# A change to a kernel

A Trainium2 kernel in raw Bass. Each change is traced through the code before it is run; then its result is given, and at the end why.

## The inputs

From the reference program:

~~~python
kernel_name = 'mk_macaron_d2_jaxref_r8_3435a4'
~~~

The reference program's inputs, by name, type and shape:

~~~text
L0_attn_x: float32 [16, 256, 128]
L0_attn_wq: float32 [128, 1024]
L0_attn_wk_down: float32 [128, 64]
L0_attn_wv_down: float32 [128, 64]
L0_attn_wk_up: float32 [32, 128]
L0_attn_wv_up: float32 [32, 128]
L0_attn_wo: float32 [1024, 128]
L0_ffn_router_w: float32 [8, 128]
L0_ffn_expert_fc: float32 [8, 128, 512]
L0_ffn_expert_proj: float32 [8, 128, 512]
L1_attn_Wq: float32 [128, 128]
L1_attn_Wk: float32 [128, 32]
L1_attn_Wv: float32 [128, 32]
L1_attn_Wo: float32 [128, 128]
L1_ffn_router_w: float32 [32, 128]
L1_ffn_router_bias: float32 [32]
L1_ffn_gate_w: float32 [32, 128, 128]
L1_ffn_up_w: float32 [32, 128, 128]
L1_ffn_down_w: float32 [32, 128, 128]
L1_ffn_sgate_w: float32 [512, 128]
L1_ffn_sup_w: float32 [512, 128]
L1_ffn_sdown_w: float32 [128, 512]
~~~

## The kernel

This version passes the check below. Parts that the changes do not touch are left out, as marked.

~~~python
import numpy as np
import concourse.bass as bass
from concourse import mybir
from contextlib import ExitStack
F32, F16, BF16, I32, U32 = (mybir.dt.float32, mybir.dt.float16, mybir.dt.bfloat16, mybir.dt.int32,
                            mybir.dt.uint32)
ALU = mybir.AluOpType
ACT = mybir.ActivationFunctionType
AX = mybir.AxisListType
P = 128
D = 128
TOKENS = 4096
NT = TOKENS // P
GT = 4
NG = NT // GT
# ... lines 16 to 21 left out
class Moe:
    def __init__(self, tag, E, K, J, H, parts):
        self.tag, self.E, self.K, self.J, self.H, self.parts = tag, E, K, J, H, parts
        self.tiles = NT // parts
        self.ET = E * self.tiles
        self.HC = H // P
        blocks = TOKENS * K // P // parts + E - 1
# ... lines 29 to 31 left out
        self.steps, self.blocks = self.part_steps * parts, self.part_blocks * parts
        self.YC = 0.5
        self.slot = [g % 4 for g in range(NG)] if K == 1 else [0, 1, 0, 1, 0, 1, 2, 3]
        self.turn = [self.slot[:g].count(u) for g, u in enumerate(self.slot)]
L0 = Moe("top1", E=8, K=1, J=2, H=512, parts=2)
L1 = Moe("top4", E=32, K=4, J=4, H=128, parts=2)
# ... lines 38 to 43 left out
ZERO_PIECES = {"top1": 2, "top4": 24}
PHASES = ["moe0", "attn0", "moe0", "moe1", "attn1", "moe1"]
class Signal:
    def __init__(self, sem):
        self.sem, self.base = sem, 0
    def at(self, n):
        return self.sem, n + self.base
# ... lines 51 to 67 left out
def build(nc, a, out, phases=None):
    phases = phases or PHASES
    ctx = ExitStack()
    with ctx:
        def sb(name, shape, dt):
            return ctx.enter_context(nc.sbuf_tensor(name, shape, dt))
        def signal(name):
            return Signal(ctx.enter_context(nc.semaphore(name)))
        X = sb("X", [P, NT * D], F32)
        XN = sb("XN", [P, NT * D], F32)
        XNH = XN[:, :].bitcast(F16)
        XT = sb("XT", [P, NG * 2 * GC], F16)
        FC = [sb(f"FC{i}", [P, L0.E * 512], F16) for i in range(2)]
        PJ = sb("PJ", [P, L0.E * 512], F32)
        WGU = sb("WGU", [P, 2, 2, L1.E * P], F16)
        WD = sb("WD", [P, L1.E * P], F32)
        SG = [sb(f"SG{i}", [P, SC * P], F16) for i in range(2)]
        SU = [sb(f"SU{i}", [P, SC * P], F16) for i in range(2)]
        SD = sb("SD", [P, SC * D], F32)
        RW = {L.tag: [sb(f"RW{L.tag}{i}", [P, L.E], F16) for i in range(2)] for L in (L0, L1)}
        BIAS = sb("BIAS", [P, L1.E], F32)
        IDH = sb("IDH", [P, P], F16)
        IDF = sb("IDF", [P, P], F32)
        TRI = sb("TRI", [P, P], F16)
        ONES = sb("ONES", [P, P], F16)
        IOTAE = sb("IOTAE", [P, L1.E], F32)
        IOTAB = sb("IOTAB", [P, 1], F32)
        STAT = sb("STAT", [P, NT, 6], F32)
        MEAN, VAR, TMPS, RSTD, ZSUM = (sb(n, [P, NT], F32) for n in ("MEAN", "VAR", "TMPS", "RSTD", "ZSUM"))
        HVAR = sb("HVAR", [P, NT], F32)
        HALFNEG = sb("HALFNEG", [P, NT], F32)
        M8 = sb("M8", [P, NT, 8], F32)
        I8 = sb("I8", [P, NT, 8], U32)
        IF = sb("IF", [P, NT, 8], F32)
        CNT = sb("CNT", [P, L1.E + 1], F32)
        NBE, BEND, ADJ, CMP = (sb(n, [P, L1.E], F32) for n in ("NBE", "BEND", "ADJ", "CMP"))
        SPARE = sb("SPARE", [P, 1], F32)
        BEX = sb("BEX", [P, 1], F32)
# ... lines 106 to 112 stand in the diff
        area_at = [0]
        def area(shape, dt, start=None):
            if start is not None:
                area_at[0] = start
            n = int(np.prod(shape))
            words = n if dt == F32 else -(-n // 2)
            v = AREA[:, area_at[0]:area_at[0] + words]
            area_at[0] += words
            assert area_at[0] <= AREA_WORDS
            v = v if dt == F32 else v.bitcast(dt)
            if len(shape) == 2:
                v = v.rearrange("p (a b) -> p a b", b=shape[1])
            if len(shape) == 3:
                v = v.rearrange("p (a b c) -> p a b c", b=shape[1], c=shape[2])
            return v
        LG = area([L1.E * NT], F32, 0)
# ... lines 129 to 152 left out
        VP0 = area([NT, KV * 65], F16)
# ... lines 154 to 192 left out
        for L in (L0, L1):
            L.xs = [nc.dram_tensor(f"slots_{L.tag}_{q}", [L.part_blocks * P, D], F32, kind="Internal").ap()
                    for q in range(L.parts)]
            L.ys = [nc.dram_tensor(f"results_{L.tag}_{q}", [L.part_blocks * P, D], F32, kind="Internal").ap()
                    for q in range(L.parts)]
# ... lines 198 to 200 left out
        zeros, filled = signal("zeros_ready"), {L.tag: signal("slots_zeroed_" + L.tag) for L in (L0, L1)}
        cst_step, consts = signal("constant_steps"), signal("constants_ready")
        written = signal("output_written")
        ln_stat, ln_step = (signal("ln_" + n) for n in ("statistics", "steps"))
# ... lines 205 to 207 left out
        logits, rt_step, rt_shift, rt_exp = (signal("logits"), signal("route_steps"), signal("route_shifted"),
                                             signal("route_exp"))
        rt_choice, rt_pos, rt_bex, rt_brow, rt_tab, rt_row = (signal(n) for n in (
# ... lines 211 to 216 left out
        bl_tr, bl_xhi, bl_xt, bl_up, bl_act, bl_h, bl_dn, bl_y, bl_st = (signal(n) for n in (
# ... lines 218 to 225 left out
        for name, (hi, lo), n in (("rw0", RW["top1"], L0.E), ("fc", FC, 4096), ("sg", SG, 512), ("su", SU, 512), ("rw1", RW["top4"], L1.E),
# ... lines 227 to 237 left out
        def setup_sync(sp):
# ... lines 239 to 241 left out
            for n, (src, hi, lo, m) in enumerate(splits):
# ... lines 243 to 245 left out
                if n == 2:
                    sp.wait_ge(*zeros.at(1))
                    for piece in range(ZERO_PIECES["top1"]):
                        zero_slots(sp, L0, piece)
# ... lines 250 to 253 left out
        def zero_slots(sp, L, piece):
            n = L.part_blocks * L.parts // 4 // ZERO_PIECES[L.tag]
            xs = L.xs[piece * L.parts // ZERO_PIECES[L.tag]].rearrange("(n p j) c -> p n (j c)", p=P, j=4)
            at = piece % (ZERO_PIECES[L.tag] // L.parts) * n
            sp.dma_start(xs[:, at:at + n, :], ZERO[:, :].unsqueeze(1).to_broadcast([P, n, GT * D])
                         ).then_inc(filled[L.tag].sem, 16)
        def setup_pool(pool):
# ... lines 261 to 263 left out
            nc.gpsimd.iota(IOTAE[:, :], pattern=[[1, L1.E]], base=0, channel_multiplier=0,
                           allow_small_or_imprecise_dtypes=True).then_inc(consts.sem, 1)
            nc.gpsimd.iota(IOTAB[:, :], pattern=[[P, 1]], base=0, channel_multiplier=1,
                           allow_small_or_imprecise_dtypes=True).then_inc(consts.sem, 1)
            pool.wait_ge(*cst_step.at(2))
            nc.gpsimd.affine_select(out=IDF[:, :], in_=IDF[:, :], compare_op=ALU.not_equal, fill=1.0, base=0,
                                    pattern=[[-1, P]], channel_multiplier=1).then_inc(cst_step.sem, 1)
            nc.gpsimd.affine_select(out=TRI[:, :], in_=ONES[:, :], compare_op=ALU.is_gt, fill=0.0, base=0,
# ... lines 272 to 276 left out
                act.wait_ge(*staged[n % 3].at(16 * (n // 3 + 1)))
                nc.scalar.activation(hi, STG[:, n % 3, :m], ACT.Copy, scale=SW).then_inc(w_hi.sem, 1)
        def split_vector(dve, first, last):
            for n, (src, hi, lo, m) in list(enumerate(splits))[first:last]:
                dve.wait_ge(*w_hi.at(n + 1))
                nc.vector.scalar_tensor_tensor(out=lo, in0=STG[:, n % 3, :m], scalar=SW, in1=hi,
                                               op0=ALU.mult, op1=ALU.subtract).then_inc(w_lo.sem, 1)
        class Chain:
            def __init__(self, eng, sig, n=0):
                self.eng, self.sig, self.n = eng, sig, n
            def __call__(self, ins):
                self.n += 1
                ins.then_inc(self.sig.sem, 1)
                self.eng.wait_ge(*self.sig.at(self.n))
# ... lines 291 to 296 stand in the diff
            logits.base = NG * len([ph for ph in phases[:k] if ph in ("moe0", "moe1")])
        def ln_scales(link, t0, t1):
            c = slice(t0, t1)
            link(nc.vector.tensor_tensor(TMPS[:, c], STAT[:, c, 1], STAT[:, c, 4], ALU.subtract))
            link(nc.vector.tensor_tensor(VAR[:, c], STAT[:, c, 2], STAT[:, c, 5], ALU.add))
            link(nc.vector.tensor_scalar(VAR[:, c], VAR[:, c], 1.0 / (D * SX * SX), EPS / (SX * SX), ALU.mult,
                                         ALU.add))
            link(nc.vector.scalar_tensor_tensor(out=TMPS[:, c], in0=TMPS[:, c], scalar=0.25 / (SX * SX),
                                                in1=TMPS[:, c], op0=ALU.mult, op1=ALU.mult))
            link(nc.vector.tensor_tensor(VAR[:, c], VAR[:, c], TMPS[:, c], ALU.add))
            nc.vector.tensor_tensor(MEAN[:, c], STAT[:, c, 1], STAT[:, c, 4], ALU.add)
            link(nc.vector.tensor_scalar(TMPS[:, c].bitcast(I32), VAR[:, c].bitcast(I32), 1, None,
                                         ALU.arith_shift_right))
            nc.vector.tensor_scalar(HVAR[:, c], VAR[:, c], -0.5, None, ALU.mult)
            link(nc.vector.tensor_scalar(RSTD[:, c].bitcast(I32), TMPS[:, c].bitcast(I32), -1.0, RSQRT_SEED, ALU.mult,
# ... lines 312 to 324 left out
        def ln_transpose(pe, g, at=0):
# ... lines 326 to 331 left out
        def ln_half(act, g, at=0):
# ... lines 333 to 335 left out
        def ln_rest(dve, g, at=0):
# ... lines 337 to 347 left out
        def ln_vector(dve, first, link):
# ... lines 349 to 353 left out
            dve.wait_ge(*ln_stat.at(NT))
            ln_scales(link, 0, NT)
            for g in range(NG):
                ln_center(dve, g)
                if g > 0:
                    ln_rest(dve, g - 1)
            ln_rest(dve, NG - 1)
        def ln_scalar(act):
            for g in range(NG):
                ln_half(act, g)
        def ln_tensor(pe, L):
            if L:
                pe.wait_ge(*w_lo.at(FIRST if L is L0 else len(splits)))
            for g in range(NG):
                ln_transpose(pe, g)
                if L and g > 0:
                    ln_logits(pe, L, g - 1)
# ... lines 371 to 378 stand in the diff
                nc.tensor.matmul(banks(4)[:, :n], TRI[:, :], MH[:, :n], start=True, stop=True)
                nc.tensor.matmul(banks(6)[:, :n], ONES[:, :], MH[:, :n], start=True, stop=True
                                 ).then_inc(rt_pos.sem, 1)
# ... lines 382 to 395 stand in the diff
            tq = slice(T0, T0 + TQ)
            lg = LG[:, :ET].rearrange("p (t e) -> p t e", e=E)
            ex = EX[:, :ET].rearrange("p (t e) -> p t e", e=E)
            def et(buf):
                return buf[:, :ET].rearrange("p (e t) -> p e t", t=TQ)
            got = banks(2 + q)[:, :ET].rearrange("p (t e) -> p t e", e=E)
            if L is L1:
                link(nc.vector.scalar_tensor_tensor(out=lg, in0=got, scalar=1.0 / (SX * SW),
                                                    in1=BIAS[:, :].unsqueeze(1).to_broadcast([P, TQ, E]),
                                                    op0=ALU.mult, op1=ALU.add))
            else:
                link(nc.vector.tensor_scalar(lg, got, 1.0 / (SX * SW), None, ALU.mult))
            for t in range(TQ):
                ins = nc.vector.max(M8[:, T0 + t, :], lg[:, t, :])
            link(ins)
            for t in range(TQ):
                ins = nc.vector.max_index(I8[:, T0 + t, :], M8[:, T0 + t, :], lg[:, t, :])
# ... lines 413 to 419 left out
            for k in range(K):
# ... lines 421 to 423 left out
            if K == 1:
                nc.vector.tensor_copy(MH[:, :ET], OH[0][:, :ET]).then_inc(rt_choice.sem, 1)
            else:
                link(nc.vector.tensor_tensor(SLOT[:, :ET], OH[0][:, :ET], OH[1][:, :ET], ALU.add))
                link(nc.vector.tensor_tensor(PICK[:, :ET], OH[2][:, :ET], OH[3][:, :ET], ALU.add))
                nc.vector.tensor_tensor(MH[:, :ET], SLOT[:, :ET], PICK[:, :ET], ALU.add).then_inc(rt_choice.sem, 1)
            dve.wait_ge(*rt_pos.at(q + 1))
# ... lines 431 to 447 left out
            link(nc.vector.reduce_sum(BEX[:, 0:1], CMP[:, :E], axis=AX.X))
            nc.vector.tensor_scalar(BEX[:, :], BEX[:, :], float(E - 1), float(L.HC * P), ALU.min, ALU.mult
                                    ).then_inc(rt_bex.sem, 1)
            link(nc.vector.tensor_tensor(SLOT[:, :ET], SLOT[:, :ET], pos, ALU.add))
            link(nc.vector.tensor_tensor(et(SLOT), et(SLOT), ADJ[:, :E].unsqueeze(2).to_broadcast([P, E, TQ]),
                                         ALU.add))
            m = TQ * K
            for k in range(K):
                link(nc.vector.tensor_tensor(PICK[:, :ET], OH[k][:, :ET], SLOT[:, :ET], ALU.mult))
                link(nc.vector.reduce_sum(DST[:, k:m:K], PICK[:, :ET].rearrange("p (e t) -> p t e", t=TQ),
                                          axis=AX.X))
            lj = L.J.bit_length() - 1
            link(nc.vector.tensor_copy(DSI[0][:, :m], DST[:, :m]))
            link(nc.vector.tensor_scalar(DSI[1][:, :m], DSI[0][:, :m], P - 1, lj, ALU.bitwise_and,
                                         ALU.logical_shift_left))
            link(nc.vector.tensor_scalar(DSI[2][:, :m], DSI[0][:, :m], 7, L.J - 1, ALU.arith_shift_right,
# ... lines 464 to 470 stand in the diff
                                  banks(5)[0:1, 0:L.part_blocks]).then_inc(rt_tab.sem, 1)
            if L is L1:
                def per_tile(buf):
                    return buf[:, tq].unsqueeze(2).to_broadcast([P, TQ, 4])
                w4, zs = W4[:, tq, :], ZSUM[:, tq]
                dve.wait_ge(*rt_exp.at(2 * q + 2))
                link(nc.vector.reduce_sum(zs, ex, axis=AX.X))
                link(nc.vector.reciprocal(zs, zs))
                link(nc.vector.tensor_tensor(w4, w4, per_tile(ZSUM), ALU.mult))
                link(nc.vector.reduce_sum(zs, w4, axis=AX.X))
                link(nc.vector.tensor_scalar(zs, zs, 1e-12, None, ALU.max))
                link(nc.vector.reciprocal(zs, zs))
                link(nc.vector.scalar_tensor_tensor(out=w4, in0=w4, scalar=L.YC, in1=per_tile(ZSUM),
# ... lines 484 to 493 stand in the diff
        def carry_wait():
            nc.gpsimd.tensor_tensor(SPARE[0:1, :], HALFNEG[0:1, 0:1], HALFNEG[0:1, 0:1], ALU.add)
        def keep_step(pool, q, chunk):
            if q == 0 and chunk > 3:
                pool.wait_ge(*sh_h.at(SC * (chunk - 3)))
            if q == 1 and chunk > 2:
                pool.wait_ge(*bl_h.at(3 * (chunk - 2)))
        def dispatch_pool(pool, L):
            pool.wait_ge(*filled[L.tag].at(16 * ZERO_PIECES[L.tag]))
            for n in range(NT * L.K):
                t = n // L.K
                q = t // L.tiles
                if n % (L.tiles * L.K) == 0:
                    pool.wait_ge(*rt_row.at(q + 1))
# ... lines 508 to 514 stand in the diff
        def shared_groups(half, group):
            for g in range(half * NG // 2, (half + 1) * NG // 2):
                group(g)
        TAIL = [([0], []), ([1], [2]), ([3], [4]), ([5], [])]
        TAIL_END = [6, 7]
        def shared_tensor(pe, half, k=None):
            pe.wait_ge(*w_lo.at(len(splits)))
            pe.wait_ge(*w_down.at(48))
            pe.wait_ge(*rt_tab.at(L1.parts))
            def up(g, j):
                wait(pe, sh_h, g * SC + j - 1)
                for b, w in ((j % 2, SG), (2 + j % 2, SU)):
                    ins = product3(banks(b), [w[h][:, j * P:(j + 1) * P] for h in range(2)],
                                   [XT[:, bass.ds(g * 2 * GC + h * GC, GC)] for h in range(2)])
# ... lines 529 to 556 left out
            pe.wait_ge(*bl_y.at(L1.steps))
# ... lines 558 to 569 left out
        def shared_scalar(act, half, k=None):
# ... lines 571 to 587 left out
            act.wait_ge(*bl_h.at(L1.steps))
# ... lines 589 to 599 left out
        def shared_add(dve, g):
            dve.wait_ge(*sh_y.at(g + 1))
            x = X[:, bass.ds(g * GC, GC)]
# ... lines 603 to 617 left out
        def blocks_sync(sp, L):
            sp.wait_ge(*rt_step.at(route_steps(L)))
            sp.wait_ge(*dp_sent[0].at(16 * L.tiles * L.K))
            XC = L.J * D
            def of_step(s):
                q = s // L.part_steps if is_static(s) else part[0]
                rows = L.xs[q].rearrange("(n p j) c -> p n (j c)", p=P, j=L.J)
                return rows[:, bass.ds(s - q * L.part_steps, 1), :].rearrange("p a c -> p (a c)")
# ... lines 626 to 628 left out
            def step(s, u):
                if is_static(s) and s == L.part_steps - 3 and L.parts == 2:
                    sp.wait_ge(*dp_sent[1].at(16 * L.tiles * L.K))
                if not is_static(s) or s < L.steps - 3:
# ... lines 633 to 637 left out
            for q in range(L.parts):
                part[0] = q
                stepped(sp, q * L.part_steps, (q + 1) * L.part_steps, step)
            sp.wait_ge(*bl_y.at(L.steps))
        def store_result(act, L, s, u, q):
            act.wait_ge(*bl_y.at(s + 1))
            rows = L.ys[q].rearrange("(n p j) c -> p n (j c)", p=P, j=L.J)
            nc.scalar.dma_start(rows[:, bass.ds(s - q * L.part_steps, 1), :].rearrange("p a c -> p (a c)"),
                                YS[:, u % 2, :L.J * D]).then_inc(bl_st[u % 2].sem, 16)
        def blocks_tensor(pe, L):
            pe.wait_ge(*w_lo.at(len(splits)))
            pe.wait_ge(*w_down.at(48))
            pe.wait_ge(*rt_tab.at(L.parts))
# ... lines 651 to 662 left out
            def up_weights(ex, j):
                return [(FC[0][:, bass.ds(ex[j] + c * P, P)], FC[1][:, bass.ds(ex[j] + c * P, P)])
                        for c in range(L.HC)]
            def down_weights(ex, j):
                return [PJ[:, bass.ds(ex[j] + c * D, D)] for c in range(L.HC)]
# ... lines 668 to 682 left out
            def down(s, u, ex):
# ... lines 684 to 687 left out
                if not (is_static(s) and s < 2):
                    pe.wait_ge(*bl_y.at(s - 1))
# ... lines 690 to 695 left out
                ins.then_inc(bl_dn.sem, 1)
            def load_experts(s, u):
                src = (BTAB[0:1, s * L.J:(s + 2) * L.J] if is_static(s) else
                       BTAB[0:1, bass.ds(s * L.J, 2 * L.J)])
# ... lines 700 to 702 left out
            def step(s, u):
                if not (is_static(s) and s == L.steps - 1):
# ... lines 705 to 708 left out
                if u % 2 == 0 and not (is_static(s) and s + 2 >= L.steps):
# ... lines 710 to 712 left out
            stepped(pe, 0, L.steps, step)
            down(L.steps - 1, 3, experts(3))
        def top4_tensor(pe):
            L = L1
            pe.wait_ge(*w_down.at(48))
            pe.wait_ge(*rt_tab.at(L.parts))
# ... lines 719 to 721 left out
            def load_experts(s, u):
                src = BTAB[0:1, s * L.J:(s + 1) * L.J] if is_static(s) else BTAB[0:1, bass.ds(s * L.J, L.J)]
# ... lines 724 to 736 left out
            def up(s, u):
                ex = experts(u)
                weights = [[WGU[:, h, :, bass.ds(ex[j], P)] for h in range(2)] for j in range(L.J)]
# ... lines 740 to 759 left out
            def down(s, u):
                ex = experts(u)
                weights = [WD[:, bass.ds(ex[j], D)] for j in range(L.J)]
# ... lines 763 to 765 left out
                if not (is_static(s) and s < 2):
                    pe.wait_ge(*bl_y.at(s - 1))
# ... lines 768 to 771 left out
                ins.then_inc(bl_dn.sem, 1)
            def step(s, u):
# ... lines 774 to 779 left out
                if not (is_static(s) and s + 2 >= L.steps):
# ... lines 781 to 783 left out
                if ends:
# ... lines 785 to 787 left out
                    if s + 1 < L.steps:
# ... lines 789 to 792 left out
            for q in range(L.parts):
                stepped(pe, q * L.part_steps, (q + 1) * L.part_steps, step)
        def top4_scalar(act):
            L = L1
            def result(s, u):
                act.wait_ge(*bl_dn.at(s + 1))
                if not (is_static(s) and s < 2):
                    act.wait_ge(*bl_st[u % 2].at(s // 2 * 16 if is_static(s) else (s - u % 2) // 2 * 16))
                nc.scalar.activation(YS[:, u % 2, :], banks(6 + u % 2), ACT.Copy).then_inc(bl_y.sem, 1)
# ... lines 802 to 808 left out
            def step(s, u):
# ... lines 810 to 822 left out
                if ends:
                    result(s - 1, (u - 1) % 4)
                    result(s, u)
                    if s + 1 < L.steps:
                        x_copy(s + 1, (u + 1) % 4)
            x_copy(0, 0)
            for q in range(L.parts):
                part[0] = q
                stepped(act, q * L.part_steps, (q + 1) * L.part_steps, step)
        def top4_step_vector(dve, s, u):
            v = u % 2
            def hidden_copy(s, v):
                dve.wait_ge(*bl_ht.at(s + 1))
                if not (is_static(s) and s < 2):
                    dve.wait_ge(*bl_dn.at(s - 1))
# ... lines 838 to 856 left out
            if ends:
                hidden_copy(s, v)
                if s + 1 < L1.steps:
                    x_rest(s + 1, (v + 1) % 2)
        def blocks_scalar(act, L):
# ... lines 862 to 867 left out
            def result(s, u):
                act.wait_ge(*bl_dn.at(s + 1))
                if not (is_static(s) and s < 2):
                    act.wait_ge(*bl_st[u % 2].at(s // 2 * 16 if is_static(s) else (s - u % 2) // 2 * 16))
                nc.scalar.activation(YS[:, u % 2, :YCOL], banks(6 + u % 2)[:, :YCOL], ACT.Copy
                                     ).then_inc(bl_y.sem, 1)
                store_result(act, L, s, u, s // L.part_steps if is_static(s) else part[0])
            part = [0]
            def step(s, u):
                v = u % 2
                if not (is_static(s) and s == L.steps - 1):
# ... lines 879 to 887 left out
            for q in range(L.parts):
                part[0] = q
                stepped(act, q * L.part_steps, (q + 1) * L.part_steps, step)
            result(L.steps - 1, 3)
        def blocks_vector(dve, L, last):
# ... lines 893 to 897 left out
            def step(s, u):
# ... lines 899 to 902 left out
                if not (is_static(s) and s == L.steps - 1):
                    xt(s + 1, (u + 1) % 4)
                dve.wait_ge(*bl_act.at(s + 1))
                if not (is_static(s) and s < 2):
                    dve.wait_ge(*bl_dn.at(s - 1))
                nc.vector.scalar_tensor_tensor(out=HF[:, v, :HCOL], in0=banks(2 + 2 * v, 2), scalar=1.0 / (SX * SW),
                                               in1=HA[:, :HCOL], op0=ALU.mult, op1=ALU.mult).then_inc(bl_h.sem, 1)
            if L is L0:
                xt(0, 0)
            stepped(dve, 0, L.part_steps, step)
            if L.parts == 2:
                for s in range(L.part_steps, L.steps):
# ... lines 915 to 918 left out
                    if L is L0 and n % 2 == 1 and n > 3:
# ... lines 920 to 922 left out
        def combine_pool(pool, L):
            GK = GT * L.K
            for g in range(NG):
                if g * GT % L.tiles == 0:
                    for u in range(2):
                        pool.wait_ge(*bl_st[u].at(8 * L.part_steps * (g * GT // L.tiles + 1)))
                u = L.slot[g]
                wait(pool, cb_add[u], L.turn[g])
                for c in range(GK):
                    if L is L1 and g < NG // 2 and c % 8 == 0 and 2 * g + c // 8 > 1:
                        pool.wait_ge(*bl_h.at(L.part_steps + 3 * (2 * g + c // 8 - 1)))
                    if L is L1 and g > max(EARLY, NG // 2) and c == 0:
                        pool.wait_ge(*sh_h.at(SC * g))
# ... lines 936 to 942 stand in the diff
        def combine_rounds(dve, L, g, last, rounds):
            u, GK = L.slot[g], GT * L.K
            if 0 in rounds:
                dve.wait_ge(*cb_got[u].at((L.turn[g] + 1) * (16 * GK)))
                dve.wait_ge(*sh_add.at(g + 1))
            y = slots[L.tag][u]
            for k in rounds:
                if k > 0:
                    dve.wait_ge(*cb_step.at(g * 3 + k))
                for j in range(GT):
                    t, c = g * GT + j, j * L.K + k
                    x = X[:, t * D:(t + 1) * D]
                    ins = nc.vector.scalar_tensor_tensor(out=x, in0=y[:, c * D:(c + 1) * D],
                                                         scalar=W4[:, t, k:k + 1], in1=x,
                                                         op0=ALU.mult, op1=ALU.add)
                ins.then_inc(cb_step.sem if k < L.K - 1 else cb_add[u].sem, 1)
            if L.K - 1 in rounds and not last:
# ... lines 960 to 962 left out
        def combine_last_group(dve, last):
# ... lines 964 to 966 left out
            for j in range(GT):
                t = g * GT + j
                dve.wait_ge(*cb_tile[j].at(16 * L.K))
                for k in range(L.K):
                    c = j * L.K + k
                    if k > 0:
                        dve.wait_ge(*cb_tstep.at(j * (L.K - 1) + k))
# ... lines 974 to 977 left out
                    if k < L.K - 1:
# ... lines 979 to 984 left out
        def combine_group(dve, L, g, last):
# ... lines 986 to 988 left out
            if L is L1:
                combine_rounds(dve, L, g, last, range(L.K))
                return
            u, GK = L.slot[g], GT * L.K
            dve.wait_ge(*cb_got[u].at((L.turn[g] + 1) * (16 * GK)))
# ... lines 994 to 1007 left out
        def combine_vector(dve, L, k, link, nxt):
# ... lines 1009 to 1012 left out
                dve.wait_ge(*ln_stat.at(t1))
                ln_scales(link, t0, t1)
            if L is L0:
                for g in range(0, NG, 2):
                    if g == 0:
                        scales(0, NT // 2)
                    together = 4 if nxt == "attn0" and g == NG // 2 else 0 if nxt == "attn0" and g > NG // 2 else 2
                    if g >= NG // 2 and together:
                        for n in range(g, g + together):
                            combine_group(dve, L, n, last)
                        scales(g * GT, (g + together) * GT)
                    for n in range(g, g + together):
                        ln_center(dve, n)
                    for n in (g, g + 1):
# ... lines 1027 to 1032 stand in the diff
            for i, (early, late) in enumerate(TAIL):
                g = NG // 2 + i
                if k:
                    for n in early:
                        ln_center(dve, n)
                shared_group_vector(dve, g)
                if k and i > 1:
                    ln_rest(dve, TAIL[i - 1][1][0], 5)
                if i > 0:
                    combine_group(dve, L, g - 1, last)
                    if k:
                        scales((g - 1) * GT, g * GT)
                if k:
                    for n in early:
                        ln_rest(dve, n, 5)
                    for n in late:
                        ln_center(dve, n)
            shared_add(dve, NG - 1)
            if k:
                ln_center(dve, NG - 2)
            combine_group(dve, L, NG - 1, last)
            if k:
                scales((NG - 1) * GT, NT)
                ln_rest(dve, NG - 2, 5)
                ln_center(dve, NG - 1)
                ln_rest(dve, NG - 1, 5)
        def combine_scalar(act, k, nxt):
            ln_base(k)
            for g in range(0, NG, 2):
                for n in (g, g + 1):
# ... lines 1063 to 1068 stand in the diff
                for n in (g, g + 1):
                    ln_transpose(pe, n)
                if L:
                    for n in (g, g + 1):
# ... lines 1073 to 1078 stand in the diff
         b_m, b_q2tr, b_q2, b_oc, b_vt, b_on, b_otr, b_ot, b_y, b_oadd, b_nstep, b_rstep, b_s, b_max, b_st,
         b_exp, b_pv) = (signal("attn1_" + n) for n in (
             "weights", "constants", "weights_hi", "weights_lo", "pack_steps", "projected", "rotated",
             "v_copied", "packed", "k_transposed", "k_copied", "q_transposed", "q_copied", "max_written",
             "q_max_transposed", "q_max_copied", "values_copied", "values_turned", "values_normed",
             "values_transposed", "values_t_copied", "output", "added", "norm_steps", "rotation_steps",
             "scores_by_query", "max", "scores_by_key", "exp", "values"))
        b_pack_k = signal("attn1_k_packed")
        (a_w, a_cst, a_prod, a_whi, a_wlo, a_k, a_khi, a_klo, a_v, a_vhi, a_vlo, a_q, a_qhi, a_qlo, a_s, a_max,
         a_s0, a_max0, a_mt, a_mc, a_st, a_ex, a_phi, a_plo, a_pv, a_rc, a_on, a_ohi, a_olo, a_ot, a_oc,
         a_out, a_add) = (signal("attn0_" + n) for n in (
             "weights", "constants", "weight_products", "weights_hi", "weights_lo", "k_products", "k_hi", "k_lo",
             "v_products", "v_hi", "v_lo", "q_products", "q_hi", "q_lo", "scores_upper", "max_upper",
             "scores_lower", "max_lower", "max_transposed", "max_copied", "scores_by_key", "exp",
# ... lines 1093 to 1165 left out
        def attn0_pool(pool):
# ... lines 1167 to 1171 left out
            for m, sign in ((MASK, 1), (MASKT, -1)):
                nc.gpsimd.affine_select(out=m.rearrange("p (r c) -> p r c", c=P),
                                        in_=MASKF.rearrange("p (r c) -> p r c", c=P), compare_op=ALU.is_ge,
                                        fill=-1e30, base=0, pattern=[[0, 4], [-sign, P]], channel_multiplier=sign
                                        ).then_inc(a_cst.sem, 1)
            pool.wait_ge(*a_cst.at(6))
            for half in range(2):
                pool.wait_ge(*ln_xt.at((half + 1) * NG // 2))
                nc.gpsimd.memset(XNH[96:97, half * NT * D:(half + 1) * NT * D], MSCALE).then_inc(a_cst.sem, 1)
# ... lines 1181 to 1388 left out
        def attn0_vector(dve, last):
            def max_upper(u):
                dve.wait_ge(*a_s.at(u + 1))
                wait(dve, a_mt, u - 1)
                nc.vector.reduce_max(MX0[:, u % 2, 4:8], PS[:, 0:2, :].rearrange("p b (r k) -> p (b r) k", k=256),
                                     axis=AX.X).then_inc(a_max.sem, 1)
            def max_lower(u):
                dve.wait_ge(*a_s0.at(u + 1))
                nc.vector.reduce_max(MX0[:, u % 2, 0:4], banks(0).rearrange("p (r k) -> p r k", k=P), axis=AX.X
# ... lines 1398 to 1459 left out
        def tile_exists(i, c):
            return not is_static(i) or 0 <= c < NT
        def tile_turns(eng, turn):
            for c in range(-5, 3):
                turn(0, c)
            with eng.Fori(0, (NT - 8) // 8) as i:
                for c in range(3, 11):
                    turn(i, c)
            for c in range(NT - 5, NT + 3):
# ... lines 1469 to 1510 left out
        def attn1_tensor(pe):
# ... lines 1512 to 1557 left out
            def project(i, c):
# ... lines 1559 to 1561 left out
                x = [XT[:, bass.ds((i * 2 + c // 4) * 2 * GC + n * GC + c % 4 * P, P)] for n in range(2)]
                product3(banks(0)[:, 0:352], x, [AW[n][:, :] for n in range(2)]).then_inc(b_proj.sem, 1)
            def q_four(c, sig):
# ... lines 1565 to 1567 left out
                ins.then_inc(sig.sem, 1)
            def turn(i, c):
                t = i * 8 + c
                for g in range(4):
# ... lines 1572 to 1579 left out
                    if g == 0 and tile_exists(i, c + 1):
                        wait(pe, b_m, t + 2)
                        wait(pe, b_q1, t + 3 if tile_exists(i, c + 2) else NT)
                        wait(pe, b_q2, t + 1)
                        q_four(c + 1, b_q2tr)
                    if g == 0 and tile_exists(i, c - 3):
                        wait(pe, b_on, t - 2)
                        wait(pe, b_rope, t + 5 if tile_exists(i, c + 4) else NT)
# ... lines 1588 to 1662 left out
        def attn1_vector(dve, last):
# ... lines 1664 to 1688 left out
            def turn(i, c):
# ... lines 1690 to 1695 left out
                for g in range(4):
                    if tile_exists(i, c + 2):
                        wait(dve, b_s, 4 * t + g + 9)
                        nc.vector.reduce_max(by_group(MX[:, c % 2, :], g),
                                             PS[:, 2:4, :].rearrange("p b (r k) -> p b r k", k=256), axis=AX.X
# ... lines 1701 to 1705 left out
                    if g == 1 and tile_exists(i, c - 3):
                        wait(dve, b_y, t - 2)
                        x = X[:, bass.ds((t - 3) * D, D)]
# ... lines 1709 to 1718 left out
        ATTN1_COUNTS = {b_w: 64, b_cst: 9, b_whi: 1, b_wlo: 1, b_pack_k: NT, b_pstep: 2 * NT}
        ATTN1_COUNTS.update({s: NT for s in (b_proj, b_rope, b_v, b_pack, b_ktr, b_kt, b_q1tr, b_q1, b_m,
                                             b_q2tr, b_q2, b_on, b_otr, b_ot, b_y, b_oadd, b_nstep, b_rstep)})
        ATTN1_COUNTS.update({s: NT for s in (b_oc, b_vt)})
        ATTN1_COUNTS.update({s: 4 * NT for s in (b_s, b_max, b_st, b_exp, b_pv)})
        def moe_counts(L):
            c = {rt_step: route_steps(L), bl_tr: L.steps, bl_xt: L.steps, bl_up: L.steps, bl_act: L.steps,
                 bl_xhi: L.steps, bl_h: L.steps, bl_dn: L.steps, bl_y: L.steps}
            c.update({x: L.parts for x in (rt_choice, rt_pos, rt_bex, rt_brow, rt_tab, rt_row)})
            c.update({dp_sent[q]: 16 * L.tiles * L.K for q in range(L.parts)})
            for u in range(2):
                c.update({bl_st[u]: 8 * L.steps})
            for u in range(4):
                c.update({cb_got[u]: 16 * GT * L.K * L.slot[:NG - (L is L1)].count(u), cb_add[u]: L.slot.count(u)})
            for u in range(4):
                c[bl_load[u]] = 4 * L.steps
            if L is L1:
                c.update({bl_ht: L.steps, bl_hc: L.steps})
                c.update({rt_shift: 2 * L.parts, rt_exp: 2 * L.parts, sh_gu: NT, sh_silu: NT, sh_h: NT,
                          sh_y: NG, sh_add: NG, sh_t: NG, sh_tc: NG, cb_step: 3 * NG - 3, cb_tstep: 3 * GT})
                c.update({cb_tile[j]: 16 * L.K for j in range(GT)})
            return c
        def counts(ph):
            c = {}
            if ph in ("moe0", "moe1"):
                c.update(moe_counts(L0 if ph == "moe0" else L1))
            if ph == "attn0":
                c.update(ATTN0_COUNTS)
            if ph == "attn1":
                c.update(ATTN1_COUNTS)
# ... lines 1749 to 1754 stand in the diff
            ready = [(x_loaded.sem, 16)]
            for n, ph in enumerate(phases):
                ln_base(n)
                run(ph, ready, n, phases[n + 1] if n + 1 < len(phases) else None)
                for s, c in counts(ph).items():
                    s.base += c
                if ph in ("moe0", "moe1"):
                    ready = [(cb_add[u].sem, cb_add[u].base) for u in range(4)]
                    if n + 1 < len(phases):
                        ready = None
                if ph == "attn0":
                    ready = [(a_add.sem, a_add.base)]
                if ph == "attn1":
                    ready = [(b_oadd.sem, b_oadd.base)]
# ... lines 1769 to 1771 left out
        def _(sp):
            setup_sync(sp)
            def run(ph, ready, n, nxt):
                if ph in ("moe0", "moe1"):
                    blocks_sync(sp, L0 if ph == "moe0" else L1)
                    if not nxt:
                        write_groups(sp, L1)
                if nxt == "attn0":
# ... lines 1780 to 1788 left out
        def _(pool):
            setup_pool(pool)
            def run(ph, ready, n, nxt):
                if ph in ("moe0", "moe1"):
                    L = L0 if ph == "moe0" else L1
                    dispatch_pool(pool, L)
                    combine_pool(pool, L)
                if ph == "attn0":
                    attn0_pool(pool)
                if ph == "attn1":
                    attn1_pool(pool)
            each_phase(run)
        @block.scalar
        def _(act):
            split_scalar(act, 0, FIRST)
            def run(ph, ready, n, nxt):
                if ready:
                    for s, c in ready:
                        act.wait_ge(s, c)
                    ln_scalar(act)
# ... lines 1809 to 1815 stand in the diff
                    if L is L1:
                        act.wait_ge(*rt_row.at(L.parts))
                        shared_scalar(act, 0)
                    if L is L1:
                        top4_scalar(act)
                    else:
                        blocks_scalar(act, L)
                    if L is L1:
                        shared_scalar(act, 1, k)
                    else:
                        combine_scalar(act, k, nxt)
                if ph == "attn0":
                    attn0_scalar(act)
                if ph == "attn1":
                    attn1_scalar(act)
            each_phase(run)
        @block.vector
        def _(dve):
            nc.vector.memset(ZERO[:, :], 0.0).then_inc(zeros.sem, 1)
            split_vector(dve, 0, FIRST)
            norm_link = Chain(dve, ln_step)
            def run(ph, ready, n, nxt):
                if ready:
                    for s, c in ready:
                        dve.wait_ge(s, c)
                    ln_vector(dve, n == 0, norm_link)
# ... lines 1842 to 1848 stand in the diff
                    if L is L1:
                        shared_vector(dve)
                    blocks_vector(dve, L, not nxt)
                    combine_vector(dve, L, k, norm_link, nxt)
                if ph == "attn0":
                    attn0_vector(dve, not nxt)
                if ph == "attn1":
                    attn1_vector(dve, not nxt)
            each_phase(run)
        @block.tensor
        def _(pe):
            for L in (L0, L1):
                L.regs = [[pe.alloc_register(f"{L.tag}_expert{u}_{j}") for j in range(L.J)] for u in range(4)]
            def run(ph, ready, n, nxt):
                layers = {"moe0": L0, "moe1": L1}
                if ready:
                    pe.wait_ge(*consts.at(CONSTS))
                    for s, c in ready:
                        pe.wait_ge(s, c)
                    ln_tensor(pe, layers.get(ph))
# ... lines 1869 to 1875 stand in the diff
                        top4_tensor(pe)
                    else:
                        blocks_tensor(pe, L)
                    if L is L1:
                        shared_tensor(pe, 1, k)
                    else:
                        combine_tensor(pe, k, layers.get(nxt), nxt)
                if ph == "attn0":
                    attn0_tensor(pe)
                if ph == "attn1":
                    attn1_tensor(pe)
            each_phase(run)
INS = ["x", "fc", "pj", "rw0", "wg", "wu", "wd", "sg", "su", "sd", "rw1", "bias", "wqT", "woh", "wkd", "wvd", "wkuT", "wvuP",
       "aqkv", "awo", "acos", "asin"]
# ... lines 1890 to 1948 left out
~~~

## The check

Each version is built for the chip and then run in the instruction-level simulator with its race detector on. The run must end, and the outputs must be finite and agree with the reference within bounds. A version can fail by a data race, a semaphore race, a deadlock, NaN or inf, wrong values, a read of memory that it has not written, or a refusal by the build. The simulator fills memory that was never written with NaN and refuses most reads of bytes that still belong to an earlier tile.

## Change 1, to the kernel above

~~~diff
--- before.py
+++ after.py
@@ -106,7 +106,7 @@
         BTAB = sb("BTAB", [1, 2 * P], I32)
         DST = sb("DST", [P, NT * 4], F32)
         DSI = [sb(f"DSI{i}", [P, NT * 4], I32) for i in range(3)]
-        ROW = sb("ROW", [P, NT * 4], I32)
+        ROWS = {L.tag: sb("ROW" + L.tag, [P, NT * L.K], I32) for L in (L0, L1)}
         W4 = sb("W4", [P, NT, 4], F32)
         ZERO = sb("ZERO", [P, GT * D], F32)
         AREA = sb("AREA", [P, AREA_WORDS], F32)
@@ -291,6 +291,9 @@
         def statistics(tile):
             return nc.vector.bn_stats(STAT[:, bass.ds(tile, 1), :].rearrange("p a b -> p (a b)"),
                                       X[:, bass.ds(tile * D, D)]).then_inc(ln_stat.sem, 1)
+        def ahead(L, sign):
+            for sig in (rt_step, rt_choice, rt_pos, rt_bex, rt_brow, rt_tab, rt_row):
+                sig.base += sign * moe_counts(L)[sig]
         def ln_base(k):
             for sig, n in LN_COUNTS.items():
                 sig.base = k * n
@@ -371,8 +374,8 @@
             if L:
                 ln_logits(pe, L, NG - 1)
         LN_COUNTS = {ln_stat: NT, ln_norm: NG, ln_hi: NG, ln_tr: NG, ln_xt: NG}
-        def route_tensor(pe, L):
-            for q in range(L.parts):
+        def route_tensor(pe, L, parts):
+            for q in parts:
                 pe.wait_ge(*rt_choice.at(q + 1))
                 wait(pe, rt_row, q)
                 n = L.ET
@@ -382,14 +385,14 @@
                 pe.wait_ge(*rt_bex.at(q + 1))
                 wait(pe, rt_tab, q)
                 nc.tensor.transpose(banks(5)[0:1, 0:P], BEX[:, :], IDF[:, :]).then_inc(rt_brow.sem, 1)
-        def route_vector(dve, L):
-            link = Chain(dve, rt_step)
+        def route_vector(dve, L, parts):
+            link = Chain(dve, rt_step, parts[0] * route_steps(L) // L.parts)
             if L is L1:
                 dve.wait_ge(*bias_loaded.at(16))
-            for q in range(L.parts):
+            for q in parts:
                 dve.wait_ge(*logits.at((q + 1) * NG // L.parts))
                 route_part(dve, L, q, link)
-            assert link.n == route_steps(L)
+            assert link.n == (parts[-1] + 1) * route_steps(L) // L.parts
         def route_part(dve, L, q, link):
             E, K, ET, TQ = L.E, L.K, L.ET, L.tiles
             T0 = q * TQ
@@ -464,7 +467,7 @@
                                          ALU.bitwise_and))
             link(nc.vector.tensor_tensor(DSI[1][:, :m], DSI[1][:, :m], DSI[2][:, :m], ALU.bitwise_or))
             link(nc.vector.tensor_scalar(DSI[2][:, :m], DSI[0][:, :m], ~(L.J * P - 1), None, ALU.bitwise_and))
-            nc.vector.tensor_tensor(ROW[:, T0 * K:T0 * K + m], DSI[1][:, :m], DSI[2][:, :m], ALU.bitwise_or
+            nc.vector.tensor_tensor(ROWS[L.tag][:, T0 * K:T0 * K + m], DSI[1][:, :m], DSI[2][:, :m], ALU.bitwise_or
                                     ).then_inc(rt_row.sem, 1)
             dve.wait_ge(*rt_brow.at(q + 1))
             nc.vector.tensor_copy(BTAB[0:1, q * L.part_blocks:(q + 1) * L.part_blocks],
@@ -484,10 +487,10 @@
                                                     op0=ALU.mult, op1=ALU.mult))
         def route_steps(L):
             return L.parts * (5 + (0 if L.K == 1 else 2) + 3 + 5 + 2 + 2 + 2 + 2 * L.K + 5 + (7 if L is L1 else 0))
-        def route_scalar(act, L):
+        def route_scalar(act, L, parts):
             if L is L1:
                 ex = EX[:, :L.ET]
-                for q in range(L.parts):
+                for q in parts:
                     for n, v in enumerate((ex, W4[:, q * L.tiles:(q + 1) * L.tiles, :])):
                         act.wait_ge(*rt_shift.at(2 * q + n + 1))
                         nc.scalar.activation(v, v, ACT.Exp).then_inc(rt_exp.sem, 1)
@@ -508,7 +511,7 @@
                 if L is L1 and n % 8 == 0:
                     keep_step(pool, q, n // 8 % 8)
                 nc.gpsimd.indirect_dma_start(
-                    out=L.xs[q], out_offset=bass.IndirectOffsetOnAxis(ap=ROW[:, n:n + 1], axis=0),
+                    out=L.xs[q], out_offset=bass.IndirectOffsetOnAxis(ap=ROWS[L.tag][:, n:n + 1], axis=0),
                     in_=XN[:, t * D:(t + 1) * D], in_offset=None).then_inc(dp_sent[q].sem, 16)
                 if L is L0 and q == 1 and n % 4 == 3:
                     pool.wait_ge(*dp_sent[q].at(16 * (n % (L.tiles * L.K) + 1)))
@@ -936,7 +939,7 @@
                     got = cb_tile[c // L.K] if L is L1 and g == NG - 1 else cb_got[u]
                     nc.gpsimd.indirect_dma_start(
                         out=slots[L.tag][u][:, c * D:(c + 1) * D], out_offset=None, in_=L.ys[g * GT // L.tiles],
-                        in_offset=bass.IndirectOffsetOnAxis(ap=ROW[:, g * GK + c:g * GK + c + 1], axis=0)
+                        in_offset=bass.IndirectOffsetOnAxis(ap=ROWS[L.tag][:, g * GK + c:g * GK + c + 1], axis=0)
                     ).then_inc(got.sem, 16)
                     if L is L0 and c == 3 and g < NG // 2:
                         pool.wait_ge(*got.at(16 * (L.turn[g] * GK + c + 1)))
@@ -1027,6 +1030,11 @@
                         ln_rest(dve, n)
                     if nxt == "attn0":
                         attn0_head(dve, g // 2, attn0_weights_vector, q_lo, k_lo, v_lo)
+                    if nxt == "moe1" and g + 2 == NG // 2:
+                        dve.wait_ge(*bl_dn.at(L0.steps))
+                        ahead(L0, 1)
+                        route_vector(dve, L1, [0])
+                        ahead(L0, -1)
                 return
             if k:
                 scales(0, NT // 2)
@@ -1063,6 +1071,8 @@
                     ln_half(act, n)
                 if nxt == "attn0":
                     attn0_head(act, g // 2, attn0_weights_scalar, q_hi, k_hi, v_hi)
+                if nxt == "moe1" and g + 2 == NG // 2:
+                    route_scalar(act, L1, [0])
         def combine_tensor(pe, k, L, nxt):
             ln_base(k)
             for g in range(0, NG, 2):
@@ -1073,6 +1083,11 @@
                         ln_logits(pe, L, n)
                 if nxt == "attn0":
                     attn0_head(pe, g // 2, attn0_weights_tensor, q_product, kv_products, None)
+                if nxt == "moe1" and g + 2 == NG // 2:
+                    pe.wait_ge(*bl_y.at(L0.steps))
+                    ahead(L0, 1)
+                    route_tensor(pe, L1, [0])
+                    ahead(L0, -1)
         bl_st = [bl_st, signal("block_stored1")]
         bl_ht, bl_hc = signal("block_hidden_turned"), signal("block_hidden_copied")
         (b_w, b_cst, b_whi, b_wlo, b_pstep, b_proj, b_rope, b_v, b_pack, b_ktr, b_kt, b_q1tr, b_q1,
@@ -1749,6 +1764,8 @@
             return c
         every = [s for s in {**moe_counts(L0), **moe_counts(L1), **ATTN0_COUNTS,
                                **ATTN1_COUNTS}]
+        def parts_left(n, L):
+            return range(1 if phases[n] == "moe1" and phases[n - 1] == "moe0" else 0, L.parts)
         def each_phase(run):
             for s in every:
                 s.base = 0
@@ -1809,7 +1826,7 @@
                 k = n + 1 if nxt else None
                 if ph in ("moe0", "moe1"):
                     L = L0 if ph == "moe0" else L1
-                    route_scalar(act, L)
+                    route_scalar(act, L, parts_left(n, L))
                 if n == 0:
                     split_scalar(act, FIRST, len(splits))
                 if ph in ("moe0", "moe1"):
@@ -1842,7 +1859,7 @@
                 k = n + 1 if nxt else None
                 if ph in ("moe0", "moe1"):
                     L = L0 if ph == "moe0" else L1
-                    route_vector(dve, L)
+                    route_vector(dve, L, parts_left(n, L))
                 if n == 0:
                     split_vector(dve, FIRST, len(splits))
                 if ph in ("moe0", "moe1"):
@@ -1869,7 +1886,7 @@
                 k = n + 1 if nxt else None
                 if ph in ("moe0", "moe1"):
                     L = L0 if ph == "moe0" else L1
-                    route_tensor(pe, L)
+                    route_tensor(pe, L, parts_left(n, L))
                     if L is L1:
                         shared_tensor(pe, 0)
                     if L is L1:
~~~

### Trace

1. Hunks in order.
 - `ROW` [P,128] I32 becomes `ROWS["top1"]` [P,32] and `ROWS["top4"]` [P,128].
 - New `ahead(L, sign)` shifts the trace-time bases of seven `rt_` signals.
 - `route_tensor`, `route_vector` and `route_scalar` take `parts`. The chain starts at `parts[0] * route_steps(L) // L.parts`, and the closing assert changes.
 - Three users of `ROW` move: the write in `route_part`, `dispatch_pool` and `combine_pool`.
 - `combine_vector`, `combine_scalar` and `combine_tensor` gain top4's part 0 routing at `g + 2 == NG // 2`, that is g=2. New waits are on `bl_dn` (Vector) and `bl_y` (PE).
 - `parts_left` drops part 0 for a moe1 straight after a moe0. Three callers use it.

2. Where does the moved code run? PHASES is moe0, attn0, moe0, moe1, attn1, moe1. Only n=2 has ph=moe0 and nxt=moe1. At n=3, `phases[2]` is moe0, so the range is [1]. At n=5, `phases[4]` is attn1, so both parts run. At n=0 the first comparison is false. Part 0 of the first moe1 is therefore routed once, in phase 2, and part 1 in phase 3, with the same choice on PE, Vector and Scalar.

3. Are the bases right? In phase 2 the bases hold one finished moe0 (n=0), so `rt_row` has base 2. Phase 2's own L0 routing brings the real value to 4. `ahead(L0, 1)` makes the base 4, so `rt_row.at(1)` is 5, the first L1 row. After `ahead(L0, -1)` the phase end adds 2, so phase 3 has base 4. `dispatch_pool` waits for 5, which the early part meets, then 6, which part 1 meets. The same arithmetic serves `rt_choice`, `rt_pos`, `rt_bex`, `rt_brow` and `rt_tab`, all counted `L.parts`.

4. The chain: `rt_step` base plus `route_steps(L0)`, starting at n=0, ends at half of `route_steps(L1)`. `route_steps` is `L.parts * (...)`, so half is exact. Phase 3 builds `Chain(dve, rt_step, half)` and ends at the full count, satisfying the assert. `blocks_sync` waits for the full count, still the last increment.

5. `rt_shift` and `rt_exp` are not in `ahead`. `moe_counts` gives them an entry only `if L is L1`, so their base in phase 2 is 0 and needs no shift. Scalar waits for 1 and 2 and increments `rt_exp` to 2, and Vector waits `rt_exp.at(2 * q + 2)` = 2. In phase 3 part 1 uses 3, 4 and 4.

6. Logits: `ln_base(k)` with k=3 counts two moe phases before index 3, so the base is 16. PE's `ln_logits` for groups 0..3 gives 20. Vector waits `logits.at(4)` = 20. In phase 3 the base is again 16 and part 1 waits for 24. The start of `combine_vector` is left out; the Scalar and PE versions print their `ln_base(k)`.

7. Can the engines wait in a circle? On reaching the inserted code, Vector has done `ln_center` and `ln_rest` for 0..3, Scalar `ln_half` for 0..3, and PE transposes and logits for 0..3. Vector then increments `rt_choice`; PE, past `bl_y.at(L0.steps)`, multiplies and increments `rt_pos`; Vector gives `rt_bex`; PE gives `rt_brow`; Vector waits for Scalar's exps. Scalar has already executed its last `result`, so `bl_y` is met, and `down(L.steps - 1, ...)` on PE precedes `combine_tensor`, so `bl_dn` is met. Pool's gathers for groups 4..7 wait on `cb_add` turn 1, from adds of groups 0..3. In `combine_vector` the adds printed begin only with `g >= NG // 2`, so the earlier four belong to `blocks_vector`, whose body is partly left out. Nothing printed makes routing wait on those gathers, hence no cycle.

8. Row indices: would Vector overwrite rows that Pool still uses for L0's gathers of groups 4..7? With one `ROW` it would: top4 part 0 covers columns 0..63 and L0 uses 0..31. Now the write goes to `ROWS["top4"]` and those gathers read `ROWS["top1"]`. The widths fit: 32 tiles × 1 and 32 × 4. Growth is 128 bytes per partition.

9. `BTAB`: top4 part 0 overwrites columns from 0, where L0's experts stood. PE loads experts for step s before its down, and Vector's `bl_dn.at(L0.steps)` follows the last down. This write also comes after `rt_brow`. `BEX`, `CNT`, `DST` and `DSI` are used by routing, already finished for L0. `W4`: L0 has no weight step in `route_steps` and `route_scalar` does nothing for it; the body of the L0 `combine_group` is left out.

10. PSUM: routing takes bank 2 (logits), 4, 5 and 6. Bank 6 was read by Scalar's `result`; PE's `bl_y.at(L0.steps)` orders the new matmul after it, as the Trainium skill's PSUM page demands for one bank and two engines. Banks 2..5 were read by Vector's hidden-layer product; the final down depends on that product. After `rt_brow` PE goes on to `ln_transpose(4)`. The function's banks are in left-out lines. Logits stay in bank 2 across the transposes, and part 1's logits go to bank 3, so those printed uses do not meet. In phase 3 PE waits `rt_row` and `rt_tab` at 1 before reusing 4, 6 and 5.

11. Early dispatch: Pool may now pass `rt_row.at(1)` in phase 3 before Vector finishes groups 4..7. It reads `XN` tiles 0..15 only; these were centered before their transposes and logits, which precede the row write. Tiles 16..31 wait for `rt_row.at(2)`, after part 1. L1's slots are covered by `filled`.

12. AREA: `LG`, `EX`, `SLOT`, `PICK`, `OH` are now live while L0's last gathers may land in `slots["top1"]` and its last `YS` stores may run. Vector's `bl_dn` wait covers PE reads of hidden data, not those DMAs. Do they overlap? Only `LG` at 0 is shown; the slots, `YS` and remaining placements are left out. The printed lines show no overlap and do not exclude one.

13. Weighing: counters, parts, row tables, `BTAB` and bank 6 all close. The riskiest new access is the write to `BTAB` and the route scratch during L0's tail; `dve.wait_ge(*bl_dn.at(L0.steps))` closes the table, and the split `ROWS` closes the indices. A remaining data race through left-out AREA placements is possible but unsupported by a printed line. The forecast is a pass with moderate confidence.

Verdict before the run: it passes the check (chance of passing: 64 in 100).

### Result

The version passed the check.

## Why change 1 passed

A near version failed with a data race:

~~~text
RaceCondition: Single-core race (core 0)
WRITE(ROW) without proper synchronization with prior op READ(ROW) that updates combine_gathered0 to 208, but this WRITE only waited on combine_gathered0 >= 192.
Prior Instruction I-1296 :  PL DMACopy out=[dt.float32@AREA_set+11264:[[15360, 128], [1, 128]]] in=[dt.float32@results_top1_1_set:[[128, 3072], [1, 128]], dt.int32@ROW_set+16:[[128, 128], [1, 1]], R[Pool_last_index_1294]] queue=qPoolDynamic mode=Copy oob_is_err=True cce_op=AluOpType.bypass single_packet=False ant_dge_precooked=False  update:S[combine_gathered0]+=16
[cut]
~~~

From that version to this one:

~~~diff
--- before.py
+++ after.py
@@ -107,5 +107,5 @@
         DST = sb("DST", [P, NT * 4], F32)
         DSI = [sb(f"DSI{i}", [P, NT * 4], I32) for i in range(3)]
-        ROW = sb("ROW", [P, NT * 4], I32)
+        ROWS = {L.tag: sb("ROW" + L.tag, [P, NT * L.K], I32) for L in (L0, L1)}
         W4 = sb("W4", [P, NT, 4], F32)
         ZERO = sb("ZERO", [P, GT * D], F32)
@@ -468,5 +468,5 @@
             link(nc.vector.tensor_tensor(DSI[1][:, :m], DSI[1][:, :m], DSI[2][:, :m], ALU.bitwise_or))
             link(nc.vector.tensor_scalar(DSI[2][:, :m], DSI[0][:, :m], ~(L.J * P - 1), None, ALU.bitwise_and))
-            nc.vector.tensor_tensor(ROW[:, T0 * K:T0 * K + m], DSI[1][:, :m], DSI[2][:, :m], ALU.bitwise_or
+            nc.vector.tensor_tensor(ROWS[L.tag][:, T0 * K:T0 * K + m], DSI[1][:, :m], DSI[2][:, :m], ALU.bitwise_or
                                     ).then_inc(rt_row.sem, 1)
             dve.wait_ge(*rt_brow.at(q + 1))
@@ -512,5 +512,5 @@
                     keep_step(pool, q, n // 8 % 8)
                 nc.gpsimd.indirect_dma_start(
-                    out=L.xs[q], out_offset=bass.IndirectOffsetOnAxis(ap=ROW[:, n:n + 1], axis=0),
+                    out=L.xs[q], out_offset=bass.IndirectOffsetOnAxis(ap=ROWS[L.tag][:, n:n + 1], axis=0),
                     in_=XN[:, t * D:(t + 1) * D], in_offset=None).then_inc(dp_sent[q].sem, 16)
                 if L is L0 and q == 1 and n % 4 == 3:
@@ -940,5 +940,5 @@
                     nc.gpsimd.indirect_dma_start(
                         out=slots[L.tag][u][:, c * D:(c + 1) * D], out_offset=None, in_=L.ys[g * GT // L.tiles],
-                        in_offset=bass.IndirectOffsetOnAxis(ap=ROW[:, g * GK + c:g * GK + c + 1], axis=0)
+                        in_offset=bass.IndirectOffsetOnAxis(ap=ROWS[L.tag][:, g * GK + c:g * GK + c + 1], axis=0)
                     ).then_inc(got.sem, 16)
                     if L is L0 and c == 3 and g < NG // 2:
~~~

The riskiest point is top4's part 0 index write, which now happens during top1's combine. At `g + 2 == NG // 2` Vector runs `route_vector(dve, L1, [0])`, writing columns 0..63. Pool may still be gathering groups 4..7 through top1's indices in columns 16..31.

The line that keeps this right is `ROWS = {L.tag: sb("ROW" + L.tag, ...)}`: the early write goes to the top4 table, and `combine_pool` reads the top1 table.

The near version had one `ROW`. Its message names a gather reading `ROW_set+16` from `results_top1_1`. That is column 16, the first gather of group 4 (4 × 4). It raises `combine_gathered0` to 208: 128 from the first moe0, 64 from group 0, 16 from this gather. Vector had waited only for 192, that is, for group 0. The cut message does not name the writing instruction, but the diff replaces the definition of `ROW` and every use of it, and among those uses only the `bitwise_or` in `route_part` writes it.

In the kernel before the change the write came in the next phase, after Vector's `cb_got` waits for every group. The rule, from the message, is that a Vector write needs a wait covering the earlier Pool DMA read of the same bytes. Separate tables remove the shared bytes, so no wait is needed.

The trace in hindsight. The forecast was right. Step 8 decided it: one `ROW` would be overwritten under groups 4..7, and the split prevents that.

Recounted: `rt_row.at(1)` is 5, `logits` reaches 20, columns 0..63 against 0..31, growth 128 bytes.

Step 13 puts `BTAB` and the scratch first, though it also credits the split.

Step 12 rested on left-out AREA placements, step 10 partly on the banks of `ln_transpose`, step 7 on the body of `blocks_vector`, and step 9 on L0's `combine_group`. The pass settles these doubts for the simulator only; a chip run is not run.

To carry over. When routing for the next layer is moved ahead into the current layer's combine, check each table it writes against DMAs still reading it. Compare the semaphore value the writer has waited for with the value the last such read produces.
